# A change to a kernel

A Trainium2 kernel in raw Bass for eight cores. Each change is traced through the code before it is run; then its result is given, and at the end why.

## The inputs

The reference program's inputs, by name, type and shape, before any split over the cores:

~~~text
x: float32 [8, 256, 256]
ctx_2048: float32 [8, 64, 256]
mask_BxS2_ik0: int32 [8, 64]
L0_attn_Wq: float32 [256, 256]
L0_attn_bq: float32 [256]
L0_attn_Wk: float32 [256, 64]
L0_attn_bk: float32 [64]
L0_attn_Wv: float32 [256, 64]
L0_attn_bv: float32 [64]
L0_attn_Wo: float32 [256, 256]
L0_attn_bo: float32 [256]
L0_xattn_Wq: float32 [256, 256]
L0_xattn_bq: float32 [256]
L0_xattn_Wk: float32 [256, 256]
L0_xattn_bk: float32 [256]
L0_xattn_Wv: float32 [256, 256]
L0_xattn_bv: float32 [256]
L0_xattn_Wo: float32 [256, 256]
L0_xattn_bo: float32 [256]
L0_xattn_ln_gamma: float32 [256]
L0_xattn_ln_beta: float32 [256]
L0_xattn_residual_scale: float32 []
L0_ffn_gate_w: float32 [256, 8]
L0_ffn_up_w: float32 [256, 1024]
L0_ffn_down_w: float32 [1024, 256]
L0_ffn_expert_weight: float32 [256, 256]
L0_ffn_ln_gamma: float32 [256]
L0_ffn_ln_beta: float32 [256]
~~~

## The kernel

This version passes the check below. Parts that the changes do not touch are left out, as marked.

~~~python
from contextlib import ExitStack
import concourse.bass as bass
from concourse import mybir
F32 = mybir.dt.float32
F32R = mybir.dt.float32r
BF16 = mybir.dt.bfloat16
I32 = mybir.dt.int32
ALU = mybir.AluOpType
ACT = mybir.ActivationFunctionType
AX = mybir.AxisListType
NCORES = 8
P = 128
T, D = 256, 256
S2 = 64
H, G, DH = 16, 4, 16
R = H // G
NT = T // P
C = D // P
KV = G * DH
QK = D + KV
QKV = D + 2 * KV
PART = QKV // 2
QK_PARTS = (slice(0, PART), slice(PART, QK))
GP = G // 2
HP = H // GP
# ... lines 26 to 39 left out
SCORE_TILES = ([(0, 0, g) for g in range(G)] + [(1, kt, g) for kt in (1, 0) for g in (0, 1)]
               + [(1, kt, g) for kt in (1, 0) for g in (2, 3)])
# ... lines 42 to 52 stand in the diff
        def sb(name, shape, dt=F32):
            return ctx.enter_context(nc.sbuf_tensor(name, shape, dt))
        def bank(name):
            return ctx.enter_context(nc.psum_tensor(name, [P, 512], F32))
# ... lines 57 to 63 stand in the diff
        xwv = sb("xwv", [P, C, D])
        xwo = sb("xwo", [P, C, D])
        weg = sb("weg", [P, C, D + E])
        wup = sb("wup", [P, C, INTER])
        wdn = sb("wdn", [P, J, D])
        weg_hi = sb("weg_hi", [P, C, D + E], F32R)
# ... lines 70 to 76 stand in the diff
        mask_i = sb("mask_i", [P, 1], I32)
        warm = sb("warm", [P, P], BF16)
# ... lines 79 to 92 left out
        def row(name):
            return rows[:, ROWS[name][0]:ROWS[name][1]]
        x_tok = sb("x_tok", [P, NT, D])
# ... lines 96 to 102 stand in the diff
        def q_rows(t, gp):
            columns = slice(KV + HP * DH * gp, KV + HP * DH * (gp + 1))
            return qk_rot[:, t, columns].rearrange("p (h e) -> p h e", e=DH)
        q_stk = sb("q_stk", [P, NT, H, STACK], F32R)
        k_stk = sb("k_stk", [P, NT, G, STACK], F32R)
        v_pad = sb("v_pad", [P, NT, G, 3 * DH])
        qT = sb("qT", [P, G // 2, NT, R * P], F32R)
        kz = sb("kz", [P, G, T], F32R)
# ... lines 111 to 114 left out
        ctxT = sb("ctxT", [P, C, 2 * S2])
        k_bd = sb("k_bd", [P, C, 2 * S2])
# ... lines 117 to 146 left out
        bank_s2 = [bank("bank_s2_0"), bank("bank_s2_1")]
        tile_a = [bank("tile_a_0"), bank("tile_a_1")]
# ... lines 149 to 161 stand in the diff
            return (tile_a[t], tile_b[t], bank_kt, bank_s2[t])[u]
# ... lines 163 to 170 stand in the diff
                             "small_set", "bd_zero", "bd_set")]
        kz_zero = sem("kz_zero")
        bounds_set = sem("bounds_set")
        qkv_done, ctx_done, kT_done, qT_done, smax_done, qmT_done, st_done, pv_done = [
            sem(n) for n in ("qkv_done", "ctx_done", "kT_done", "qT_done", "smax_done", "qmT_done", "st_done",
                             "pv_done")]
        sum_done, y_done, x1T_done, qx_done, sx_done, xsum_done, xpv_done, yx_done = [
            sem(n) for n in ("sum_done", "y_done", "x1T_done", "qx_done", "sx_done", "xsum_done", "xpv_done",
                             "yx_done")]
        x2T_done, up_done, moe_done, down_done = [sem(n) for n in ("x2T_done", "up_done", "moe_done", "down_done")]
        k_hi_done, hi_done, kT_kept, qT_kept, qmT_kept, exp_done, x1T_kept, qx_kept_a = [
            sem(n) for n in ("k_hi_done", "hi_done", "kT_kept", "qT_kept", "qmT_kept", "exp_done", "x1T_kept",
                             "qx_kept_a")]
        kbd_done, xexp_done, x2T_kept, relu_done, moe_kept = [
            sem(n) for n in ("kbd_done", "xexp_done", "x2T_kept", "relu_done", "moe_kept")]
        qk_kept, v_kept, cos_done, rope_done, k_lo_done, lo_done, max_done, vbd_done = [
            sem(n) for n in ("qk_kept", "v_kept", "cos_done", "rope_done", "k_lo_done", "lo_done", "max_done",
                             "vbd_done")]
        rec_done, attn_done, x1_done, qx_kept_v, clip_done, xrec_done, xattn_done, dg_done, x2_done = [
            sem(n) for n in ("rec_done", "attn_done", "x1_done", "qx_kept_v", "clip_done", "xrec_done",
                             "xattn_done", "dg_done", "x2_done")]
        sin_done = sem("sin_done")
        bn_set, ones_set, xwo_set = sem("bn_set"), sem("ones_set"), sem("xwo_set")
        h_done, top_done, route_done, yg_done, out_done = [
            sem(n) for n in ("h_done", "top_done", "route_done", "yg_done", "out_done")]
        src_done = {n: sem(n + "_done") for n in in_sbuf}
        src_done.update(r1=y_done, delta=yx_done)
        bn_done = {n: sem("bn_done_" + n) for n in NORMS}
        mv_done = {n: sem("mv_done_" + n) for n in NORMS}
        rstd_done = {n: sem("rstd_done_" + n) for n in NORMS}
        weg_hi_done, weg_lo_done, wdn_hi_done, wdn_lo_done, xbo_hi_done, xbo_lo_done = [
            sem(n) for n in ("weg_hi_done", "weg_lo_done", "wdn_hi_done", "wdn_lo_done", "xbo_hi_done", "xbo_lo_done")]
        bo_hi_done, bo_lo_done, x2_hi_done, x2_lo_done, h_hi_done, h_lo_done = [
            sem(n) for n in ("bo_hi_done", "bo_lo_done", "x2_hi_done", "x2_lo_done", "h_hi_done", "h_lo_done")]
        rot_done, xbo_done, x1b_done, x2b_done = [sem(n) for n in ("rot_done", "xbo_done", "x1b_done", "x2b_done")]
        causal_done = sem("causal_done")
        block = ctx.enter_context(nc.Block())
        @block.sync
# ... lines 209 to 224 stand in the diff
            sp.dma_start(xwo[:, :, :], chunked(xwo_t)).then_inc(cross_in, 16)
            sp.dma_start(weg[:, :, :], chunked(w_expert_gate)).then_inc(up_in, 16)
            sp.dma_start(wup[:, :, :], chunked(w_up)).then_inc(up_in, 16)
            sp.dma_start(wdn[:, :, :], chunked(w_down)).then_inc(down_in, 16)
            for t in range(NT):
                sp.dma_start(out[0, t * P:(t + 1) * P, :], out_sb[:, t, :])._wait_ge(out_done, t + 1).then_inc(stored, 16)
            sp.wait_ge(stored, 16 * NT)
        @block.gpsimd
        def _(pool):
# ... lines 234 to 241 left out
                               base=0, pattern=[[-1, P]], channel_multiplier=1)._wait_ge(zeros_set, 1)
            pool.affine_select(out=identb[:, :], in_=identb[:, :], compare_op=ALU.not_equal, fill=1.0,
# ... lines 244 to 250 stand in the diff
                dst = rot_s[:, t, columns].rearrange("p (h e) -> p h e", e=DH)
# ... lines 252 to 257 stand in the diff
            def causal(m):
                n = DIAGONALS[m]
                t, kt, g = SCORE_TILES[n]
                tile = probs[:, g, t + kt, :].rearrange("p (r q) -> p r q", q=P)
                pool.affine_select(out=tile, in_=tile, compare_op=ALU.is_ge, fill=0.0, base=0,
# ... lines 263 to 269 stand in the diff
                return pool.tensor_tensor(lo, whole, hi.bitcast(F32), ALU.subtract)
            def xbo_low(t):
                left(xbo_lo[:, t, :], x_bo[:, t, :],
# ... lines 273 to 284 left out
            def plus_beta(dst, src, beta, t, done, dst_done):
                pool.tensor_tensor(dst[:, t, :], src[:, t, :], row(beta),
                                   ALU.add)._wait_ge(done, t + 1).then_inc(dst_done, 1)
            pool.affine_select(out=mask_q[:, :, :], in_=mask_q[:, :, :], compare_op=ALU.is_ge, fill=NEG,
                               base=0, pattern=[[0, R], [-1, P]], channel_multiplier=1).then_inc(masks_set, 1)
            turned(0, 0)
# ... lines 291 to 296 stand in the diff
            causal(0)
            causal(1)
# ... lines 299 to 309 left out
            plus_beta(x1_beta, x1, "x_beta", 0, x1_done, x1b_done)
            down_low(1)
            plus_beta(x1_beta, x1, "x_beta", 1, x1_done, x1b_done)
# ... lines 313 to 316 left out
            plus_beta(x2_beta, x2, "f_beta", 0, x2_done, x2b_done)
# ... lines 318 to 328 left out
            plus_beta(x2_beta, x2, "f_beta", 1, x2_done, x2b_done)
# ... lines 330 to 333 left out
        def _(pe):
            def keep_warm(n, done=None):
                for i in range(n):
                    filler = nc.tensor.matmul(bank_warm[:, 0:P], warm[:, :], warm[:, :], start=True, stop=True)
                    if done is not None and i == 0:
                        filler._wait_ge(done, 1)
            def turn(out_ap, in_ap):
                return nc.tensor.transpose(out_ap, in_ap, ident[:, :])
            def to_features(out_bank, tok, t, done):
                for c in range(C):
                    last = turn(out_bank[:, c * P:(c + 1) * P], tok[:, t, c * P:(c + 1) * P])
# ... lines 345 to 368 stand in the diff
                if t == 0:
                    pe.wait_ge(rounded_set, 1)
# ... lines 371 to 394 left out
            def scores_for_max(n):
                t, gp, first, count = (0, n // 2, 2 * (n % 2), 2) if n < G else (1, (n - G) // R, (n - G) % R, 1)
                if n == 0 or n == G:
                    pe.wait_ge(kT_kept, t + 1)
# ... lines 399 to 408 stand in the diff
                if n == G + 1:
                    pe.wait_ge(qT_kept, 2 * t + 2)
# ... lines 411 to 413 left out
                for i in range(count):
                    r = first + i
                    part = nc.tensor.matmul(blocks[:, 2 * i:2 * i + 2, :], qT[:, gp, t, r * P:(r + 1) * P],
                                            kz[:, 2 * gp:2 * gp + 2, 0:keys], start=(i == 0), stop=False)
                    if i == 0 and max_before[n] is not None:
                        part._wait_ge(max_done, max_before[n] + 1)
                nc.tensor.matmul(blocks[:, :, t * P:(t + 1) * P], identb[:, :], mask_q[:, 0:2 * count, :],
                                 start=False, stop=True).then_inc(smax_done, 1)
            def turn_q_max(t, gp):
# ... lines 423 to 425 left out
                    pe.wait_ge(qmT_kept, 2 * t + gp)
                turn_heads(bank_kt, t, gp, max_done,
# ... lines 428 to 436 stand in the diff
                nc.tensor.matmul(out_bank[:, :], kz[:, g, kt * P:(kt + 1) * P], qT[:, g // 2, t, :], start=True,
                                 stop=True)._wait_ge(qmT_kept, 2 * t + g // 2 + 1).then_inc(st_done, 1)
# ... lines 439 to 449 left out
            def sums(t, kt):
# ... lines 451 to 453 left out
                done, count = (causal_done, G * (t + 1)) if kt == t else (exp_done, 3 * G)
                last = attend(tile_b[t], lambda kt, g: ones_pad, t, kt, done, count)
# ... lines 456 to 461 stand in the diff
            def add_rows(t, hi, lo, done, count):
                nc.tensor.matmul(tile_b[t][:, 0:D], ident_r[:, :], hi, start=True,
                                 stop=False)._wait_ge(done, count)
                nc.tensor.matmul(tile_b[t][:, 0:D], ident_r[:, :], lo, start=False, stop=False)
            def project_rows(t, feat, w, c):
                return nc.tensor.matmul(tile_b[t][:, 0:D], feat[:, t, c, :], w[:, c, :], start=False, stop=(c == C - 1))
# ... lines 468 to 471 left out
            def project_out(t, c):
                if t == 0 and c == 0:
                    pe.wait_ge(attn_o_in, 16)
                project_rows(t, attnT, wo, c)._wait_ge(attn_done, C * t + c + 1).then_inc(y_done, 1)
            def turn_x1(t):
                to_features(tile_a[t], x1, t, x1_done).then_inc(x1T_done, 1)
            def project_xq(t, oc):
                if t == 0 and oc == 0:
                    pe.wait_ge(cross_in, 32)
                for c in range(C):
                    last = nc.tensor.matmul((tile_b, tile_a)[oc][t][:, 0:P], xwq[:, c, oc * P:(oc + 1) * P],
# ... lines 483 to 529 left out
            def turn_x2(t):
                to_features(tile_a[t], x2, t, x2_done).then_inc(x2T_done, 1)
# ... lines 532 to 545 left out
            def ffn_up(t, half):
                if t == 0 and half == 0:
                    pe.wait_ge(up_in, 32)
                for i in range(J // 2):
                    units = slice((half * (J // 2) + i) * P, (half * (J // 2) + i + 1) * P)
                    for c in range(C):
                        last = nc.tensor.matmul((tile_a, tile_b)[half][t][:, i * P:(i + 1) * P], wup[:, c, units],
# ... lines 553 to 556 left out
            def ffn_down_hi(t, quarter):
# ... lines 558 to 560 left out
                for j in (2 * quarter, 2 * quarter + 1):
                    for w in (wdn_hi, wdn_lo):
                        part = nc.tensor.matmul(tile_a[t][:, 0:D], h_hi[:, t, j, :], w[:, j, :],
                                                start=(j == 0 and w is wdn_hi), stop=False)
                        if j == 2 * quarter and w is wdn_hi:
                            part._wait_ge(h_hi_done, 4 * t + quarter + 1)
            def ffn_down_lo(t, quarter):
                for j in (2 * quarter, 2 * quarter + 1):
                    last = nc.tensor.matmul(tile_a[t][:, 0:D], h_lo[:, t, j, :], wdn_hi[:, j, :],
                                            start=False, stop=(j == J - 1))
                    if j == 2 * quarter:
# ... lines 572 to 578 stand in the diff
            project_qkv(1, 1)
            turn_k(0)
# ... lines 581 to 601 left out
            turn_q_max(1, 0)
            scores_for_max(10)
# ... lines 604 to 610 stand in the diff
            sums(0, 0)
            scores(6)
# ... lines 613 to 680 left out
            ffn_down_lo(1, 3)
        @block.scalar
# ... lines 683 to 688 stand in the diff
                     q_rows(t, gp).unsqueeze(2).to_broadcast([P, HP, 2, DH])
                     )._wait_ge(rope_done, 2 * t + gp + 1).then_inc(hi_done, 1)
            def split_k_hi(t):
                copy(k_stk[:, t, :, 0:4 * DH].rearrange("p g (s e) -> p g s e", e=2 * DH)[:, :, :, 0:DH],
                     qk_rot[:, t, 0:KV].rearrange("p (g e) -> p g e", e=DH).unsqueeze(2)
                     .to_broadcast([P, G, 2, DH]))._wait_ge(rope_done, 2 * t + 1).then_inc(k_hi_done, 1)
            def keep_k(t):
# ... lines 696 to 698 left out
                for odd in range(2):
                    rows_g = slice(odd * STACK, (odd + 1) * STACK)
                    last = copy(kz[rows_g, odd:G:2, t * P:(t + 1) * P],
# ... lines 702 to 705 left out
            def keep_q(t, gp):
                copy(qT[:, gp, t, :], bank_q[gp][:, :])._wait_ge(qT_done, 2 * t + gp + 1).then_inc(qT_kept, 1)
            def keep_ctx_keys():
                act.wait_ge(small_set, 1)
                for c in range(C):
                    for odd in range(2):
                        last = nc.scalar.activation(k_bd[:, c, odd * S2:(odd + 1) * S2],
                                                    bank_ctx_k[:, c * S2:(c + 1) * S2], ACT.Identity,
                                                    bias=bk_half[:, odd, c:c + 1], scale=cols[:, 4 + odd:5 + odd])
                        if c == 0 and odd == 0:
                            last._wait_ge(ctx_done, 1)
                last.then_inc(kbd_done, 1)
            def keep_q_max(t, gp):
                copy(qT[:, gp, t, :], bank_kt[:, :])._wait_ge(qmT_done, 2 * t + gp + 1).then_inc(qmT_kept, 1)
# ... lines 720 to 726 left out
            def keep_xq_a(t):
                nc.scalar.activation(qxT[:, t, 0, :], tile_b[t][:, 0:P], ACT.Identity,
                                     bias=cols[:, 0:1])._wait_ge(qx_done, 2 * t + 1).then_inc(qx_kept_a, 1)
            def cross_exps(t, u):
                nc.scalar.activation(sx[:, t, u, :, :].rearrange("p c q -> p (c q)"),
                                     bank_sx(t, u)[:, 0:C * P], ACT.Exp,
                                     scale=SCALE)._wait_ge(sx_done, 4 * t + u + 1).then_inc(xexp_done, 1)
            def relu(t, half):
                nc.scalar.activation(relu_u[:, t, 4 * half:4 * half + 4, :].rearrange("p j q -> p (j q)"),
                                     (tile_a, tile_b)[half][t][:, :],
                                     ACT.Relu)._wait_ge(up_done, 2 * t + half + 1).then_inc(relu_done, 1)
            def xbo_high(t):
                copy(xbo_hi[:, t, :], x_bo[:, t, :])._wait_ge(xbo_done, t + 1).then_inc(xbo_hi_done, 1)
            def bo_high():
                copy(bo_hi[:, :], bo_rs[:, :])._wait_ge(bounds_set, 3).then_inc(bo_hi_done, 1)
            def expert_high():
                copy(weg_hi[:, :, :], weg[:, :, :])._wait_ge(up_in, 32).then_inc(weg_hi_done, 1)
            def down_high(pair):
                copy(wdn_hi[:, 2 * pair:2 * pair + 2, :],
                     wdn[:, 2 * pair:2 * pair + 2, :])._wait_ge(down_in, 16).then_inc(wdn_hi_done, 1)
            def x2_high(t):
                copy(x2T_hi[:, t, :, :], x2T[:, t, :, :])._wait_ge(x2T_kept, t + 1).then_inc(x2_hi_done, 1)
            def square_high(t, quarter):
                units = slice(2 * quarter, 2 * quarter + 2)
                nc.scalar.activation(h_hi[:, t, units, :], relu_u[:, t, units, :],
# ... lines 752 to 772 stand in the diff
            keep_q_max(0, 1)
            expert_high()
# ... lines 775 to 791 left out
            keep_features(x1T, tile_a, 0, x1T_done, x1T_kept)
# ... lines 793 to 797 left out
            keep_features(x1T, tile_a, 1, x1T_done, x1T_kept)
# ... lines 799 to 803 left out
            keep_features(x2T, tile_a, 0, x2T_done, x2T_kept)
# ... lines 805 to 812 left out
            keep_features(x2T, tile_a, 1, x2T_done, x2T_kept)
# ... lines 814 to 818 left out
            square_high(1, 2)
            square_high(1, 3)
# ... lines 821 to 836 stand in the diff
                nc.vector.tensor_tensor(rot_c[:, t, columns].rearrange("p (h e) -> p h e", e=DH), src,
                                        rope[:, t, 0:DH].unsqueeze(1).to_broadcast([P, src.shape[1], DH]),
                                        ALU.mult)._wait_ge(qk_kept, 2 * t + part + 1).then_inc(cos_done, 1)
            def turn_sin(t, part):
                half = DH // 2
                columns = QK_PARTS[part]
                src = qk[:, t, columns].rearrange("p (h e) -> p h e", e=DH)
                nc.vector.tensor_tensor(rot_s[:, t, columns].rearrange("p (h e) -> p h e", e=DH)[:, :, half:DH],
                                        src[:, :, 0:half],
                                        rope[:, t, DH + half:2 * DH].unsqueeze(1)
                                        .to_broadcast([P, src.shape[1], half]),
                                        ALU.mult)._wait_ge(qk_kept, 2 * t + part + 1).then_inc(sin_done, 1)
            def turn_add(t, part):
                dve.wait_ge(rot_done, 2 * t + part + 1)
                dve.wait_ge(sin_done, 2 * t + part + 1)
                columns = QK_PARTS[part]
                nc.vector.tensor_tensor(qk_rot[:, t, columns], rot_c[:, t, columns], rot_s[:, t, columns],
                                        ALU.add)._wait_ge(cos_done, 2 * t + part + 1).then_inc(rope_done, 1)
            def split_k_lo(t):
                nc.vector.tensor_tensor(k_stk[:, t, :, DH:2 * DH],
                                        qk_rot[:, t, 0:KV].rearrange("p (g e) -> p g e", e=DH),
                                        k_stk[:, t, :, 0:DH].bitcast(F32),
                                        ALU.subtract)._wait_ge(k_hi_done, t + 1).then_inc(k_lo_done, 1)
            def split_lo(t, gp):
                heads = slice(HP * gp, HP * (gp + 1))
                nc.vector.tensor_tensor(q_stk[:, t, heads, 2 * DH:3 * DH], q_rows(t, gp),
# ... lines 863 to 869 stand in the diff
                for odd in range(2):
                    keys = slice(odd * S2, (odd + 1) * S2)
                    last = nc.vector.tensor_tensor(v_bd[keys, :, odd * DH:(odd + 1) * DH], v[keys, :, odd, :],
                                                   bv[keys, :, odd, :], ALU.add)
                    if odd == 0:
                        last._wait_ge(ctx_done, 1)
                last.then_inc(vbd_done, 1)
            def row_max(n):
                t = 0 if n < G else 1
                keys = P * (t + 1)
                first, heads = (4 * n, 4) if t == 0 else (2 * (n - G), 2)
                nc.vector.tensor_reduce(q_stk[:, t, first:first + heads, AT_MAX],
                                        max_banks[n][:, :].rearrange("p (r k) -> p r k", k=keys),
                                        AX.X, ALU.max)._wait_ge(smax_done, n + 1).then_inc(max_done, 1)
# ... lines 884 to 891 left out
            def normalize(name, dst, t, done):
                nc.vector.tensor_scalar(dst[:, t, :], rows_of(name, t), mv[name][:, t, 0:1],
                                        rstd[name][:, t:t + 1], ALU.subtract,
                                        ALU.mult)._wait_ge(rstd_done[name], t + 1).then_inc(done, 1)
            def scaled(name, dst, gamma, t, done):
                nc.vector.scalar_tensor_tensor(out=dst[:, t, :], in0=rows_of(name, t),
                                               scalar=mv[name][:, t, 0:1], in1=row(gamma), op0=ALU.subtract,
                                               op1=ALU.mult)._wait_ge(mv_done[name], t + 1).then_inc(done, 1)
            def residual(name, src, base, dst, t, src_done_, base_done, dst_done):
                dve.wait_ge(base_done, t + 1)
                dve.wait_ge(src_done_, t + 1)
                nc.vector.scalar_tensor_tensor(out=dst[:, t, :], in0=src[:, t, :], scalar=rstd[name][:, t:t + 1],
                                               in1=base[:, t, :], op0=ALU.mult,
                                               op1=ALU.add)._wait_ge(rstd_done[name], t + 1).then_inc(dst_done, 1)
            def first_norm(t):
                normalize("r1", x1, t, x1_done)
            def keep_xq_v(t):
                nc.vector.tensor_scalar(qxT[:, t, 1, :], tile_a[t][:, 0:P], cols[:, 1:2], None,
                                        ALU.add)._wait_ge(qx_done, 2 * t + 2).then_inc(qx_kept_v, 1)
            def clip(t, u):
                if t == 0 and u == 0:
                    dve.wait_ge(bounds_set, 2)
                part = sx[:, t, u, :, :].rearrange("p c q -> p (c q)")
                nc.vector.tensor_scalar(part, part, hi_clip[:, 0:1], EXP_LO, ALU.min,
                                        ALU.max)._wait_ge(xexp_done, 4 * t + u + 1).then_inc(clip_done, 1)
            def inverse_sums(c, t):
                nc.vector.reciprocal(rec[:, t, c, :],
                                     tile_b[t][:, c * P:(c + 1) * P])._wait_ge(sum_done, t + 1).then_inc(rec_done, 1)
# ... lines 920 to 922 left out
            def weighted(dst, inverse, c, t, done, inverse_done, dst_done):
                dve.wait_ge(done, t + 1)
                nc.vector.tensor_tensor(dst[:, t, c, :], tile_a[t][:, c * P:(c + 1) * P], inverse[:, t, c, :],
                                        ALU.mult)._wait_ge(inverse_done, C * t + c + 1).then_inc(dst_done, 1)
# ... lines 927 to 932 left out
            def square_units(t, quarter):
                units = slice(2 * quarter, 2 * quarter + 2)
                nc.vector.tensor_tensor(h[:, t, units, :], relu_u[:, t, units, :], relu_u[:, t, units, :],
                                        ALU.mult)._wait_ge(relu_done, 2 * t + quarter // 2 + 1).then_inc(h_done, 1)
            def square_low_v(t, quarter):
                dve.wait_ge(h_hi_done, 4 * t + quarter + 1)
                units = slice(2 * quarter, 2 * quarter + 2)
                nc.vector.tensor_tensor(h_lo[:, t, units, :], h[:, t, units, :], h_hi[:, t, units, :].bitcast(F32),
                                        ALU.subtract)._wait_ge(h_done, 4 * t + quarter + 1).then_inc(h_lo_done, 1)
            def x2_low(t):
                nc.vector.tensor_tensor(x2T_lo[:, t, :, :], x2T[:, t, :, :], x2T_hi[:, t, :, :].bitcast(F32),
                                        ALU.subtract)._wait_ge(x2_hi_done, t + 1).then_inc(x2_lo_done, 1)
            def bo_low():
                nc.vector.tensor_tensor(bo_lo[:, :], bo_rs[:, :], bo_hi[:, :].bitcast(F32),
                                        ALU.subtract)._wait_ge(bo_hi_done, 1).then_inc(bo_lo_done, 1)
            def top_two(t):
                nc.vector.max(top8[:, t, :], moe[:, t, D:D + E])._wait_ge(moe_kept, t + 1).then_inc(top_done, 1)
            def route_weight(t):
                nc.vector.tensor_tensor(route[:, t:t + 1], top8[:, t, 0:1], top8[:, t, 1:2],
                                        ALU.add)._wait_ge(top_done, t + 1).then_inc(route_done, 1)
            def third_sum(t):
                dve.wait_ge(route_done, t + 1)
                nc.vector.scalar_tensor_tensor(out=y3[:, t, :], in0=moe[:, t, 0:D], scalar=route[:, t:t + 1],
                                               in1=tile_a[t][:, 0:D], op0=ALU.mult,
                                               op1=ALU.add)._wait_ge(down_done, t + 1).then_inc(src_done["y3"], 1)
            def third_scaled(t):
                scaled("y3", y3_g, "f_gamma", t, yg_done)
# ... lines 960 to 963 left out
            def bias_halves():
                for odd in range(2):
                    last = nc.vector.tensor_scalar(bk_half[:, odd, :], cols[:, 2:4], cols[:, 4 + odd:5 + odd], None,
                                                   ALU.mult)
                    if odd == 0:
                        last._wait_ge(ctx_in, 64)
# ... lines 970 to 976 stand in the diff
                dve.wait_ge(bounds_set, 2)
                nc.vector.tensor_scalar(xwo_rs[:, :, :], xwo[:, :, :], rs[:, 0:1], None,
                                        ALU.mult)._wait_ge(cross_in, 32).then_inc(xwo_set, 1)
            def scaled_bias():
# ... lines 981 to 986 stand in the diff
            nc.vector.memset(v_pad[:, :, :, :].rearrange("p t g (s e) -> p (t g) s e", e=DH)[:, :, 0:3:2, :], 0.0)
            nc.vector.memset(ones_pad[:, :].rearrange("p (s e) -> p s e", e=DH)[:, 0:3:2, :], 0.0)
            nc.vector.memset(ones_pad[:, DH:2 * DH], 1.0).then_inc(ones_set, 1)
            nc.vector.memset(ones_bd[0:S2, 0:DH], 1.0)
            nc.vector.memset(ones_bd[S2:P, 0:DH], 0.0)
            nc.vector.memset(ones_bd[0:S2, DH:PAIR], 0.0)
            nc.vector.memset(ones_bd[S2:P, DH:PAIR], 1.0).then_inc(bd_set, 1)
            nc.vector.memset(bn[:, :, :, 6:7], TINY)
# ... lines 995 to 1034 stand in the diff
            row_max(7)
            row_max(8)
            row_max(9)
            row_max(10)
            row_max(11)
# ... lines 1040 to 1120 left out
def kernel(**inputs):
    import numpy as np
    from concourse.bass_utils import run_bass_kernel_spmd
    v = {name: np.asarray(a) for name, a in inputs.items()}
    at = {name: v["L0_attn_" + name] for name in ("Wq", "bq", "Wk", "bk", "Wv", "bv", "Wo", "bo")}
    xa = {name: v["L0_xattn_" + name] for name in ("Wq", "bq", "Wk", "bk", "Wv", "bv", "Wo", "bo", "ln_gamma",
                                                   "ln_beta", "residual_scale")}
    ff = {name: v["L0_ffn_" + name] for name in ("gate_w", "up_w", "down_w", "expert_weight", "ln_gamma", "ln_beta")}
    f32 = np.float32
    inv_freq = (f32(1.0) / f32(1000000.0) ** (np.arange(0, DH, 2, dtype=f32) / f32(DH))).astype(f32)
    angle = np.arange(T, dtype=f32)[:, None] * inv_freq[None, :]
    cos, sin = np.cos(angle), np.sin(angle)
    rope = np.concatenate([cos, cos, -sin, sin], axis=1).astype(f32)
# ... lines 1134 to 1142 stand in the diff
        "xwq_t": xa["Wq"].T,
        "xwk_t": xa["Wk"].T,
        "xwv_t": xa["Wv"].T,
        "xwo_t": xa["Wo"].T,
# ... lines 1147 to 1153 stand in the diff
    }
    feeds = []
    for core in range(NCORES):
        ctx_t = v["ctx_2048"][core:core + 1].transpose(0, 2, 1)
# ... lines 1158 to 1164 stand in the diff
        feeds.append({name + "_dram": np.ascontiguousarray(a) for name, a in {**own, **shared}.items()})
    nc = bass.Bass("TRN2", target_bir_lowering=False)
    args = [nc.dram_tensor(name, a.shape, mybir.dt.from_np(a.dtype), kind="ExternalInput").ap()
            for name, a in feeds[0].items()]
    out = nc.dram_tensor("out_dram", (1, T, D), F32, kind="ExternalOutput").ap()
    decoder_layer(nc, *args, out)
    result = run_bass_kernel_spmd(nc, feeds, core_ids=list(range(NCORES)))
    return np.concatenate([r["out_dram"] for r in result.results], axis=0)
~~~

## The check

Each version is built for the chip and then run in the instruction-level simulator with its race detector on. The run must end, and the outputs must be finite and agree with the reference within bounds. A version can fail by a data race, a semaphore race, a deadlock, NaN or inf, wrong values, a read of memory that it has not written, or a refusal by the build. The simulator fills memory that was never written with NaN and refuses most reads of bytes that still belong to an earlier tile.

## Change 1, to the kernel above

~~~diff
--- before.py
+++ after.py
@@ -42,11 +42,13 @@
 DIAGONALS = [n for n, (t, kt, g) in enumerate(SCORE_TILES) if kt == t]
 ROWS = {}
 _at = 0
-for _name, _n in (("bo", D), ("x_bv", D), ("x_bo", D), ("x_gamma", D), ("x_beta", D),
-                  ("f_gamma", D), ("f_beta", D), ("res_scale", 1)):
+for _name, _n in (("x_bv", D), ("x_bo", D), ("res_scale", 1), ("bo", D), ("x_gamma", D), ("x_beta", D),
+                  ("f_gamma", D), ("f_beta", D)):
     ROWS[_name] = (_at, _at + _n)
     _at += _n
 NROWS = _at
+EARLY = ROWS["bo"][0]
+LOW = 32
 def decoder_layer(nc, x, x_w, ctx_t, key_mask, w_o, xwq_t, xwk_t, xwv_t, xwo_t, w_expert_gate,
                   w_up, w_down, b_qkv, rows_in, cols_in, rope_in, out):
     with ExitStack() as ctx:
@@ -57,7 +59,8 @@
         def sem(name):
             return ctx.enter_context(nc.semaphore(name))
         xw = sb("xw", [P, C, T + QKV])
-        xT, wqkv = xw[:, :, 0:T], xw[:, :, T:T + QKV]
+        xT = [xw[:, :, 0:P], xw[:, :, P + QKV:T + QKV]]
+        wqkv = xw[:, :, P:P + QKV]
         wo = sb("wo", [P, C, D])
         xwq = sb("xwq", [P, C, D])
         xwk = sb("xwk", [P, C, D])
@@ -70,7 +73,10 @@
         weg_lo = sb("weg_lo", [P, C, D + E], F32R)
         wdn_hi = sb("wdn_hi", [P, J, D], F32R)
         wdn_lo = sb("wdn_lo", [P, J, D], F32R)
-        bqkv = sb("bqkv", [P, QKV])
+        bias_w = sb("bias_w", [LOW + 1, QKV])
+        bias_r = sb("bias_r", [LOW + 1, QKV], F32R)
+        ones_k = sb("ones_k", [LOW + 1, P], F32R)
+        primed = sb("primed", [P, 1])
         rows = sb("rows", [P, NROWS])
         cols = sb("cols", [P, 6])
         rope = sb("rope", [P, NT, 2 * DH])
@@ -96,7 +102,7 @@
         x_bo = sb("x_bo", [P, NT, D])
         xbo_hi = sb("xbo_hi", [P, NT, D], F32R)
         xbo_lo = sb("xbo_lo", [P, NT, D], F32R)
-        qk = sb("qk", [P, NT, QK])
+        qk = sb("qk", [P, NT, QKV])
         rot_c = sb("rot_c", [P, NT, QK])
         rot_s = sb("rot_s", [P, NT, QK])
         qk_rot = sb("qk_rot", [P, NT, QK])
@@ -149,13 +155,13 @@
         tile_b = [bank("tile_b_0"), bank("tile_b_1")]
         bank_kt = bank("bank_kt")
         bank_warm = bank("bank_warm")
-        qkv_banks = [bank_s2, [tile_a[1], tile_b[1]]]
+        qkv_banks = [[tile_a[1], tile_b[1]], bank_s2]
         bank_q = [tile_a[0], tile_b[0]]
         max_banks = [tile_a[1], tile_b[1]] * 2 + [tile_a[0], tile_b[0], tile_a[1], tile_b[1]] * 2
         max_before = [None, None, 0, 1, None, None, 2, 3, 4, 5, 6, 7]
         exp_banks = bank_s2 * 4 + [tile_a[1], tile_b[1]] + bank_s2
         exp_before = [None, None, 0, 1, 2, 3, 4, 5, None, None, 6, 7]
-        bank_ctx_v, bank_ctx_k = bank_s2
+        bank_ctx_v, bank_ctx_k = bank_warm[:, 0:D], bank_warm[:, D:D + C * S2]
         def rows_of(name, t):
             return tile_b[t][:, 0:D] if name in ("r1", "delta") else in_sbuf[name][:, t, :]
         def bank_sx(t, u):
@@ -163,8 +169,10 @@
         def xsum_bank(t, c):
             return (tile_b[t], bank_s2[t])[c]
         qkv_in = [sem("qkv_in_0"), sem("qkv_in_1")]
-        vec_in, ctx_in, attn_o_in, rows_landed, cross_in, up_in, down_in = [
-            sem(n) for n in ("vec_in", "ctx_in", "attn_o_in", "rows_landed", "cross_in", "up_in", "down_in")]
+        bias_in, rope_in_sb, ctx_in, attn_o_in, early_rows, rows_landed, cross_in, up_in, down_in = [
+            sem(n) for n in ("bias_in", "rope_in_sb", "ctx_in", "attn_o_in", "early_rows", "rows_landed", "cross_in",
+                             "up_in", "down_in")]
+        ones_k_set, bias_hi_done, bias_lo_done = sem("ones_k_set"), sem("bias_hi_done"), sem("bias_lo_done")
         stored = sem("stored")
         warm_set, zeros_set, ident_set, masks_set, rounded_set, stack_set, small_set, bd_zero, bd_set = [
             sem(n) for n in ("warm_set", "zeros_set", "ident_set", "masks_set", "rounded_set", "stack_set",
@@ -209,16 +217,14 @@
         def _(sp):
             def chunked(w):
                 return w.rearrange("(c p) n -> p c n", p=P)
-            for c in range(C):
-                sp.dma_start(xw[:, c, :], x_w[c * P:(c + 1) * P, :]).then_inc(qkv_in[c], 16)
-            sp.dma_start(bqkv[:, :], b_qkv).then_inc(vec_in, 16)
-            sp.dma_start(rope[:, :, :], rope_in.rearrange("(t p) e -> p t e", p=P)).then_inc(vec_in, 16)
-            sp.dma_start(cols[:, :], cols_in).then_inc(ctx_in, 16)
-            sp.dma_start(ctxT[:, :, :], chunked(ctx_t[0])).then_inc(ctx_in, 16)
+            first = P + PART
+            sp.dma_start(xw[:, :, 0:first], chunked(x_w)[:, :, 0:first]).then_inc(qkv_in[0], 16)
+            sp.dma_start(xw[:, :, first:], chunked(x_w)[:, :, first:]).then_inc(qkv_in[1], 16)
             sp.dma_start(xwk[:, :, :], chunked(xwk_t)).then_inc(ctx_in, 16)
             sp.dma_start(xwv[:, :, :], chunked(xwv_t)).then_inc(ctx_in, 16)
-            sp.dma_start(rows[:, :], rows_in).then_inc(rows_landed, 16)
-            sp.dma_start(mask_i[:, :], key_mask).then_inc(rows_landed, 16)
+            sp.dma_start(rows[:, 0:EARLY], rows_in[:, 0:EARLY]).then_inc(early_rows, 16)
+            sp.dma_start(mask_i[:, :], key_mask).then_inc(early_rows, 16)
+            sp.dma_start(rows[:, EARLY:], rows_in[:, EARLY:]).then_inc(rows_landed, 16)
             sp.dma_start(x_tok[:, :, :], chunked(x[0])).then_inc(rows_landed, 16)
             sp.dma_start(wo[:, :, :], chunked(w_o)).then_inc(attn_o_in, 16)
             sp.dma_start(xwq[:, :, :], chunked(xwq_t)).then_inc(cross_in, 16)
@@ -244,7 +250,7 @@
                                base=0, pattern=[[-1, P]], channel_multiplier=1).then_inc(ident_set, 1)
             def turned(t, part):
                 if t == 0 and part == 0:
-                    pool.wait_ge(vec_in, 32)
+                    pool.wait_ge(rope_in_sb, 16)
                 half = DH // 2
                 columns = QK_PARTS[part]
                 src = qk[:, t, columns].rearrange("p (h e) -> p h e", e=DH)
@@ -252,6 +258,10 @@
                 pool.tensor_tensor(dst[:, :, 0:half], src[:, :, half:DH],
                                    rope[:, t, DH:DH + half].unsqueeze(1).to_broadcast([P, src.shape[1], half]),
                                    ALU.mult)._wait_ge(qk_kept, 2 * t + part + 1).then_inc(rot_done, 1)
+            def keep_v(t):
+                pool.tensor_copy(v_pad[:, t, :, DH:2 * DH],
+                                 qk[:, t, QK:QKV].rearrange("p (g e) -> p g e", e=DH)
+                                 )._wait_ge(qk_kept, 2 * t + 2).then_inc(v_kept, 1)
             def inverse_root(name, t):
                 pool.tensor_tensor(rstd[name][:, t:t + 1], mv[name][:, t, 1:2], neghalf[:, :],
                                    ALU.pow)._wait_ge(mv_done[name], t + 1).then_inc(rstd_done[name], 1)
@@ -263,7 +273,7 @@
                                    pattern=[[0, R], [1, P]],
                                    channel_multiplier=-1)._wait_ge(exp_done, n + 1).then_inc(causal_done, 1)
             def x_plus_bias():
-                pool.wait_ge(rows_landed, 48)
+                pool.wait_ge(rows_landed, 32)
                 for t in range(NT):
                     pool.tensor_tensor(x_bo[:, t, :], x_tok[:, t, :], row("bo"), ALU.add).then_inc(xbo_done, 1)
             def left(lo, whole, hi):
@@ -291,6 +301,8 @@
             turned(0, 1)
             turned(1, 0)
             turned(1, 1)
+            keep_v(0)
+            keep_v(1)
             x_plus_bias()
             xbo_low(0)
             xbo_low(1)
@@ -345,24 +357,28 @@
                     if c == 0:
                         last._wait_ge(done, t + 1)
                 return last
+            def bias_qkv(t, part):
+                first = nc.tensor.matmul(qkv_banks[t][part][:, 0:PART], ones_k[:, :],
+                                         bias_r[:, part * PART:(part + 1) * PART], start=True, stop=False)
+                if t == 0 and part == 0:
+                    first._wait_ge(bias_lo_done, 1)
             def project_qkv(t, part):
                 columns = slice(part * PART, (part + 1) * PART)
                 for c in range(C):
-                    last = nc.tensor.matmul(qkv_banks[t][part][:, 0:PART], xT[:, c, t * P:(t + 1) * P],
-                                            wqkv[:, c, columns], start=(c == 0), stop=(c == C - 1))
-                    if t == 0 and part == 0:
-                        last._wait_ge(qkv_in[c], 16)
+                    last = nc.tensor.matmul(qkv_banks[t][part][:, 0:PART], xT[t][:, c, :],
+                                            wqkv[:, c, columns], start=False, stop=(c == C - 1))
+                    if t == 0 and c == 0:
+                        last._wait_ge(qkv_in[part], 16)
                 last.then_inc(qkv_done, 1)
             def project_ctx():
-                pe.wait_ge(ctx_in, 64)
-                pe.wait_ge(qk_kept, 2)
-                pe.wait_ge(v_kept, 1)
                 for oc in range(C):
                     for c in range(C):
-                        nc.tensor.matmul(bank_ctx_k[:, oc * S2:(oc + 1) * S2], xwk[:, c, oc * P:(oc + 1) * P],
+                        part = nc.tensor.matmul(bank_ctx_k[:, oc * S2:(oc + 1) * S2], xwk[:, c, oc * P:(oc + 1) * P],
                                          ctxT[:, c, 0:S2], start=(c == 0), stop=(c == C - 1))
+                        if oc == 0 and c == 0:
+                            part._wait_ge(ctx_in, 64)
                 for c in range(C):
-                    last = nc.tensor.matmul(bank_ctx_v[:, 0:D], ctxT[:, c, :], xwv[:, c, :],
+                    last = nc.tensor.matmul(bank_ctx_v, ctxT[:, c, :], xwv[:, c, :],
                                             start=(c == 0), stop=(c == C - 1))
                 last.then_inc(ctx_done, 1)
             def turn_k(t):
@@ -399,10 +415,6 @@
                     pe.wait_ge(qT_kept, 2 * t + 1)
                 if n == 2:
                     pe.wait_ge(qT_kept, 2 * t + 2)
-                if n < 2:
-                    pe.wait_ge(qk_kept, n + 3)
-                if n == 1:
-                    pe.wait_ge(v_kept, NT)
                 if n == 0:
                     pe.wait_ge(ident_set, 1)
                     pe.wait_ge(masks_set, 1)
@@ -428,9 +440,6 @@
                            (G // 2) * (gp + 1) if t == 0 else G * (gp + 2)).then_inc(qmT_done, 1)
             def scores(n):
                 t, kt, g = SCORE_TILES[n]
-                if n == 0:
-                    pe.wait_ge(vbd_done, 1)
-                    pe.wait_ge(kbd_done, 1)
                 if exp_before[n] is not None:
                     pe.wait_ge(exp_done, exp_before[n] + 1)
                 out_bank = exp_banks[n]
@@ -456,6 +465,8 @@
                 if kt == 0:
                     last.then_inc(sum_done, 1)
             def values(t, kt):
+                if t == 0:
+                    pe.wait_ge(v_kept, NT)
                 last = attend(tile_a[t], lambda kt, g: v_pad[:, kt, g, :], t, kt)
                 if kt == 0:
                     last.then_inc(pv_done, 1)
@@ -572,7 +583,13 @@
                         last._wait_ge(h_lo_done, 4 * t + quarter + 1)
                 if quarter == 3:
                     last.then_inc(down_done, 1)
-            keep_warm(30, warm_set)
+            keep_warm(26, warm_set)
+            pe.wait_ge(ones_k_set, 1)
+            bias_qkv(0, 0)
+            bias_qkv(0, 1)
+            bias_qkv(1, 0)
+            bias_qkv(1, 1)
+            keep_warm(3)
             project_qkv(0, 0)
             project_qkv(0, 1)
             project_qkv(1, 0)
@@ -604,7 +621,8 @@
             scores(3)
             scores_for_max(11)
             scores(4)
-            keep_warm(2)
+            pe.wait_ge(vbd_done, 1)
+            keep_warm(2, kbd_done)
             scores(5)
             keep_warm(1)
             turn_q_max(1, 1)
@@ -683,6 +701,13 @@
         def _(act):
             def copy(out_ap, in_ap):
                 return nc.scalar.activation(out_ap, in_ap, ACT.Copy)
+            def prime():
+                nc.scalar.activation(primed[:, :], warm[:, 0:1], ACT.Exp)._wait_ge(warm_set, 1)
+            def bias_high():
+                copy(bias_r[:, :], bias_w[:, :])._wait_ge(bias_in, 16).then_inc(bias_hi_done, 1)
+            def keep_qkv(t, part):
+                copy(qk[:, t, part * PART:(part + 1) * PART],
+                     qkv_banks[t][part][:, 0:PART])._wait_ge(qkv_done, 2 * t + part + 1).then_inc(qk_kept, 1)
             def split_hi(t, gp):
                 heads = slice(HP * gp, HP * (gp + 1))
                 copy(q_stk[:, t, heads, 0:2 * DH].rearrange("p h (s e) -> p h s e", e=DH),
@@ -752,21 +777,31 @@
                                      ACT.Square)._wait_ge(relu_done, 2 * t + quarter // 2 + 1).then_inc(h_hi_done, 1)
             def keep_expert(t):
                 copy(moe[:, t, :], bank_s2[t][:, 0:D + E])._wait_ge(moe_done, t + 1).then_inc(moe_kept, 1)
+            act.dma_start(bias_w[:, :], b_qkv).then_inc(bias_in, 16)
+            act.dma_start(rope[:, :, :], rope_in.rearrange("(t p) e -> p t e", p=P)).then_inc(rope_in_sb, 16)
+            prime()
+            act.dma_start(ctxT[:, :, :], ctx_t[0].rearrange("(c p) n -> p c n", p=P)).then_inc(ctx_in, 16)
+            act.dma_start(cols[:, :], cols_in).then_inc(ctx_in, 16)
+            bias_high()
+            keep_qkv(0, 0)
+            keep_qkv(0, 1)
             split_k_hi(0)
             split_hi(0, 0)
+            keep_qkv(1, 0)
+            keep_qkv(1, 1)
+            split_hi(0, 1)
             keep_k(0)
-            split_hi(0, 1)
             keep_q(0, 0)
             split_hi(1, 0)
             split_k_hi(1)
+            keep_q(0, 1)
             split_hi(1, 1)
-            keep_q(0, 1)
             keep_ctx_keys()
             keep_q(1, 0)
             keep_k(1)
-            bo_high()
             keep_q(1, 1)
             keep_q_max(0, 0)
+            bo_high()
             xbo_high(0)
             xbo_high(1)
             exps(0)
@@ -821,16 +856,10 @@
             keep_expert(1)
         @block.vector
         def _(dve):
-            def keep_qk(t, part):
-                columns = QK_PARTS[part]
-                nc.vector.tensor_tensor(qk[:, t, columns], qkv_banks[t][part][:, 0:columns.stop - columns.start],
-                                        bqkv[:, columns],
-                                        ALU.add)._wait_ge(qkv_done, 2 * t + part + 1).then_inc(qk_kept, 1)
-            def keep_v(t):
-                nc.vector.tensor_tensor(v_pad[:, t, :, DH:2 * DH],
-                                        qkv_banks[t][1][:, QK - PART:PART].rearrange("p (g e) -> p g e", e=DH),
-                                        bqkv[:, QK:QKV].rearrange("p (g e) -> p g e", e=DH),
-                                        ALU.add).then_inc(v_kept, 1)
+            def bias_low():
+                nc.vector.tensor_tensor(bias_r[LOW:LOW + 1, :], bias_w[LOW:LOW + 1, :],
+                                        bias_r[LOW:LOW + 1, :].bitcast(F32),
+                                        ALU.subtract)._wait_ge(bias_hi_done, 1).then_inc(bias_lo_done, 1)
             def turn_cos(t, part):
                 columns = QK_PARTS[part]
                 src = qk[:, t, columns].rearrange("p (h e) -> p h e", e=DH)
@@ -863,7 +892,7 @@
                                         q_stk[:, t, heads, 0:DH].bitcast(F32),
                                         ALU.subtract)._wait_ge(hi_done, 2 * t + gp + 1).then_inc(lo_done, 1)
             def keep_ctx_values():
-                dve.wait_ge(rows_landed, 48)
+                dve.wait_ge(early_rows, 32)
                 dve.wait_ge(bd_zero, 1)
                 bv = row("x_bv").rearrange("p (m o e) -> p m o e", o=2, e=DH)
                 v = bank_ctx_v[:, 0:D].rearrange("p (m o e) -> p m o e", o=2, e=DH)
@@ -970,7 +999,7 @@
                 last.then_inc(small_set, 1)
             def clip_bounds():
                 nc.vector.tensor_scalar(hi_clip[:, :], mask_i[:, :], 0.5, EXP_HI, ALU.is_gt,
-                                        ALU.mult)._wait_ge(rows_landed, 48).then_inc(bounds_set, 1)
+                                        ALU.mult)._wait_ge(early_rows, 32).then_inc(bounds_set, 1)
                 nc.vector.tensor_scalar(rs[:, :], row("res_scale"), 0.0, RES_MAX, ALU.max,
                                         ALU.min).then_inc(bounds_set, 1)
             def scaled_weights():
@@ -981,6 +1010,9 @@
                 nc.vector.tensor_scalar(bo_rs[:, :], row("x_bo"), rs[:, 0:1], None,
                                         ALU.mult)._wait_ge(bounds_set, 2).then_inc(bounds_set, 1)
             nc.vector.memset(warm[:, :], 0.0).then_inc(warm_set, 1)
+            nc.vector.memset(ones_k[:, :].bitcast(F32), 0.0)
+            nc.vector.memset(ones_k[0:1, :].bitcast(F32), 1.0)
+            nc.vector.memset(ones_k[LOW:LOW + 1, :].bitcast(F32), 1.0).then_inc(ones_k_set, 1)
             nc.vector.memset(kz[0:STACK, 1:G:2, :].bitcast(F32), 0.0)
             nc.vector.memset(kz[STACK:P, 0:G:2, :].bitcast(F32), 0.0).then_inc(kz_zero, 1)
             nc.vector.memset(v_bd[:, :, :], 0.0).then_inc(bd_zero, 1)
@@ -995,40 +1027,35 @@
             nc.vector.memset(bn[:, :, :, 7:8], 0.0)
             nc.vector.memset(bn[:, :, :, 8:9], D * EPS).then_inc(bn_set, 1)
             nc.vector.tensor_copy(ident_r[:, :], ident[:, :])._wait_ge(ident_set, 1).then_inc(rounded_set, 1)
-            dve.wait_ge(vec_in, 32)
-            keep_qk(0, 0)
+            bias_low()
+            dve.wait_ge(rope_in_sb, 16)
+            turn_cos(0, 0)
             turn_sin(0, 0)
-            turn_cos(0, 0)
             turn_add(0, 0)
-            keep_qk(0, 1)
-            keep_v(0)
+            turn_cos(0, 1)
             turn_sin(0, 1)
-            turn_cos(0, 1)
             split_k_lo(0)
             split_lo(0, 0)
-            keep_qk(1, 0)
-            keep_qk(1, 1)
             turn_add(0, 1)
+            turn_cos(1, 0)
             turn_sin(1, 0)
-            turn_cos(1, 0)
-            turn_cos(1, 1)
             split_lo(0, 1)
             turn_add(1, 0)
+            turn_cos(1, 1)
             turn_sin(1, 1)
+            bias_halves()
+            split_lo(1, 0)
+            split_k_lo(1)
             turn_add(1, 1)
-            keep_v(1)
-            split_lo(1, 0)
-            bias_halves()
-            split_k_lo(1)
             split_lo(1, 1)
+            row_max(0)
+            row_max(1)
             clip_bounds()
-            row_max(0)
+            keep_ctx_values()
             scaled_bias()
-            row_max(1)
-            keep_ctx_values()
-            scaled_weights()
             row_max(2)
             row_max(3)
+            scaled_weights()
             row_max(4)
             row_max(5)
             row_max(6)
@@ -1134,9 +1161,11 @@
     even = (np.arange(P) % (2 * DH) < DH).astype(f32)
     by_rank = np.arange(D).reshape(GP, 2, R, DH).transpose(0, 2, 1, 3).reshape(D)
     by_pair = np.arange(D).reshape(G, R // 2, PAIR).transpose(1, 0, 2).reshape(D)
-    row_vectors = np.concatenate([at["bo"], xa["bv"], xa["bo"], xa["ln_gamma"], xa["ln_beta"], ff["ln_gamma"],
-                                  ff["ln_beta"], xa["residual_scale"].reshape(1)])
+    row_vectors = np.concatenate([xa["bv"], xa["bo"], xa["residual_scale"].reshape(1), at["bo"], xa["ln_gamma"],
+                                  xa["ln_beta"], ff["ln_gamma"], ff["ln_beta"]])
     qkv_bias = np.concatenate([at["bk"], at["bq"][by_rank], at["bv"]])
+    bias_rows = np.zeros((LOW + 1, QKV), f32)
+    bias_rows[0] = bias_rows[LOW] = qkv_bias
     w_qkv = np.concatenate([at["Wk"], at["Wq"][:, by_rank], at["Wv"]], axis=1)
     shared = {
         "w_o": at["Wo"][by_pair],
@@ -1147,7 +1176,7 @@
         "w_expert_gate": np.concatenate([ff["expert_weight"], ff["gate_w"]], axis=1),
         "w_up": ff["up_w"],
         "w_down": ff["down_w"],
-        "b_qkv": np.broadcast_to(qkv_bias, (P, QKV)),
+        "b_qkv": bias_rows,
         "rows": np.broadcast_to(row_vectors, (P, NROWS)),
         "cols": np.stack([xa["bq"][:P], xa["bq"][P:], xa["bk"][:P], xa["bk"][P:], even, f32(1.0) - even], axis=1),
         "rope": rope,
@@ -1158,7 +1187,7 @@
         mask = v["mask_BxS2_ik0"][core][:, None]
         own = {
             "x": v["x"][core:core + 1],
-            "x_w": np.concatenate([v["x"][core].T, w_qkv], axis=1),
+            "x_w": np.concatenate([v["x"][core].T[:, 0:P], w_qkv, v["x"][core].T[:, P:T]], axis=1),
             "ctx_t": np.concatenate([ctx_t, ctx_t], axis=2),
             "key_mask": np.concatenate([mask, mask], axis=0),
         }
~~~

### Trace

1. The hunks in order.
- `ROWS`: reordered. `EARLY = ROWS["bo"][0]` = 256+256+1 = 513; `LOW = 32`.
- `xw`: x half 0, then weights, then x half 1. `xT` is now a list.
- `bqkv` goes. `bias_w`, `bias_r`, `ones_k` (33 partitions) and `primed` come. `qk` grows from 320 to 384 columns.
- `qkv_banks` swapped. `bank_ctx_v` and `bank_ctx_k` move from two banks into `bank_warm`.
- Semaphores `bias_in`, `rope_in_sb`, `early_rows`, `ones_k_set`, `bias_hi_done`, `bias_lo_done` replace `vec_in`.
- SP: loads regrouped.
- Pool: rope wait, `keep_v`, `rows_landed` 32.
- PE: `bias_qkv`; `project_qkv` with `start=False`; waits dropped in `project_ctx`, `scores_for_max`, `scores`; waits added in `values` and before `scores(5)`.
- ACT: `prime`, `bias_high`, `keep_qkv`, four DMAs, new order.
- DVE: `bias_low`, three memsets of `ones_k`, new order.
- Host: row vectors, bias rows and `x_w` rearranged.

2. Layout. PART = 192, QK = 320, QKV = 384. `first` = 128+192 = 320, so the first DMA holds x half 0 and weight columns 0:192. The second holds weight columns 192:384 and x half 1 at 512:640. `xT[1]` is `xw[:, :, 512:640]`, which matches the host concatenation. `project_qkv(0,0)` waits on `qkv_in[0]` and (0,1) on `qkv_in[1]`. The t=1 calls come later on the same PE stream, so both loads have landed. Closed.

3. Bias. Row 0 and row 32 carry the bias, and rows 1..31 are zeros. `bias_high` rounds all 33 rows after `bias_in` 16. `bias_low` replaces row 32 by the remainder after `bias_hi_done` 1. Both inputs start on partition 32, so they share a quadrant. The matmul gives hi + lo in every row. `start=True` is issued once in each of four different banks, and the projections then accumulate with `start=False`. `keep_warm(3)` between them clears only `bank_warm`. Values are right.

4. Who sets `ones_k`? The lines are `nc.vector.memset(ones_k[:, :].bitcast(F32), 0.0)`, then `memset(ones_k[0:1, :]..., 1.0)`, then `memset(ones_k[LOW:LOW + 1, :]..., 1.0).then_inc(ones_k_set, 1)`. PE waits for the last. The first writes partitions 0..32, and the second and third overwrite partitions 0 and 32. No wait stands between them. Is queue order enough for write after write? The Trainium skill's VectorE page says the drain between ops is a start-to-start gap and not a data-visibility fence; its measured cases are reads after writes, and for two writes it gives no guarantee. The kernel's own `v_bd` is zeroed on DVE with `then_inc(bd_zero, 1)`, and DVE itself waits `dve.wait_ge(bd_zero, 1)` before overwriting parts of it. `ones_bd` is set by four disjoint memsets. This pair is therefore an unordered overlapping write; it stays open as a probable race.

5. The context banks. Before, v used `bank_s2[0]` and k used `bank_s2[1]`. Now columns 0:256 and 256:384 of one 2 KiB bank hold both. The accumulation groups in `project_ctx` run one after another, so a later start clears only finished groups' bits. The values survive.

6. Who reads that bank? `keep_ctx_keys` on ACT reads `bank_ctx_k` and waits for `small_set` and `ctx_done` 1. `keep_ctx_values` on DVE reads `bank_ctx_v` and waits for `early_rows`, `bd_zero` and `ctx_done` 1. Are the two ordered by the work before them? On DVE, `split_lo(1,1)` needs `hi_done` 4, from `split_hi(1,1)` on ACT, the instruction just before `keep_ctx_keys`. DVE then runs `row_max(0)`, `row_max(1)`, `clip_bounds` and `keep_ctx_values`. `row_max(1)` needs `smax_done` 2, whose printed waits for ACT are `kT_kept` 1 and `qT_kept` 1, both met by ACT work ahead of `keep_ctx_keys`. Nothing printed makes DVE wait for `kbd_done`, nor ACT for `vbd_done`. The Trainium skill's PSUM page says any two engines on one bank and quadrant collide, reads against reads included and at disjoint columns too. A possible bank conflict, found unordered.

7. Fillers write `bank_warm[:, 0:P]`, which overlaps the context values. The added `pe.wait_ge(vbd_done, 1)` and `keep_warm(2, kbd_done)` guard the filler before `scores(5)`. Whether a filler stands between `project_ctx` and that point lies in left-out lines, so nothing is claimed.

8. Dropped waits. `scores_for_max(1)` writes `tile_b[1]`, read by `keep_qkv(0,1)`. The wait is gone, but `qT_kept` 1 comes from `keep_q(0,0)`, later on ACT, a strict FIFO. The same holds for `tile_a[1]`. `scores(0)` writes `bank_s2` after `qmT_kept` 1, later still than `keep_qkv(1,1)`. This closes if a later ACT increment covers earlier ACT instructions, as the counters of `qk_kept` themselves presuppose.

9. `keep_v` on Pool reads SBUF `qk[:, t, 320:384]` after `qk_kept` 2 and 4, legal for Pool. `values` waits `v_kept` 2 at t = 0. The zero columns of `v_pad` were covered by `v_kept` while DVE made it; now `vbd_done`, a later DVE increment that PE awaits before `scores(5)`, covers them. Closed.

10. Row loads. DVE no longer waits for `rows_landed` itself, yet `scaled` reads `row("x_gamma")`. For r1 the path runs Pool `rows_landed` 32, `xbo_done`, `xbo_hi_done`, PE `add_rows`, `y_done`, then DVE. The gamma reads come after it. `ctx_in` still totals 64: cols, ctxT, xwk and xwv. `rows_landed` totals 32.

11. Deadlock. `vbd_done` needs `row_max(1)` only; `scores_for_max(11)` already needs `max_done` 8, which DVE reaches after `keep_ctx_values`. `bo_high` needs `bounds_set` 3 from `scaled_bias`, which needs nothing of ACT's later work. `split_lo`, `split_hi` and `turn_add` alternate without a cycle: `hi_done` 2 follows `rope_done` 2, and `rope_done` 3 follows `hi_done` 2. No cycle appears in the printed lines.

12. Weighing. Values, counts and order hold. Two places lack an order: the overlapping `ones_k` memsets, met first and on every schedule, and the ACT and DVE reads of one PSUM bank. Both are of the same kind. The forecast is a data race, first at `ones_k`. The doubt is whether the detector accepts same-engine write order and lets the two reads pass.

Verdict before the run: it fails with a data race (chance of passing: 30 in 100).

### Result

The version failed with a data race.

~~~text
RaceCondition: Single-core race (core 0)
WRITE(ones_k) without proper synchronization with prior op WRITE(ones_k) which is DVE instruction #2, but this WRITE is only synchronized with DVE instructions through #0.
Prior Instruction I-676 : DVE Memset out=[dt.float32@ones_k_set:[[128, 33], [1, 128]]] mode=Const constant=0 
Current Instruction I-677 : DVE Memset out=[dt.float32@ones_k_set:[[128, 1], [1, 128]]] mode=Const constant=1065353216 
~~~

## Trying a fix

Step 4 found this fault. I-676 is the zeroing of 33 partitions, DVE #2; I-677 writes 1.0 into `ones_k[0:1, :]`, known ordered only through #0. The `LOW` memset repeats the slip. Zero bias rows make one all-ones write enough; step 6's bank overlap also gets a wait.

~~~diff
--- before.py
+++ after.py
@@ -894,4 +894,5 @@
             def keep_ctx_values():
                 dve.wait_ge(early_rows, 32)
+                dve.wait_ge(kbd_done, 1)
                 dve.wait_ge(bd_zero, 1)
                 bv = row("x_bv").rearrange("p (m o e) -> p m o e", o=2, e=DH)
@@ -1011,7 +1012,5 @@
                                         ALU.mult)._wait_ge(bounds_set, 2).then_inc(bounds_set, 1)
             nc.vector.memset(warm[:, :], 0.0).then_inc(warm_set, 1)
-            nc.vector.memset(ones_k[:, :].bitcast(F32), 0.0)
-            nc.vector.memset(ones_k[0:1, :].bitcast(F32), 1.0)
-            nc.vector.memset(ones_k[LOW:LOW + 1, :].bitcast(F32), 1.0).then_inc(ones_k_set, 1)
+            nc.vector.memset(ones_k[:, :].bitcast(F32), 1.0).then_inc(ones_k_set, 1)
             nc.vector.memset(kz[0:STACK, 1:G:2, :].bitcast(F32), 0.0)
             nc.vector.memset(kz[STACK:P, 0:G:2, :].bitcast(F32), 0.0).then_inc(kz_zero, 1)
~~~

One memset leaves no overlapping write, and `ones_k_set` still reaches 1. Rows 1 to 31 of `bias_r` are zeros, so their ones add nothing. The new `kbd_done` wait could close a cycle, but `keep_ctx_keys` needs only `bias_halves`, the context product and `keep_q(0, 1)`, and no printed line puts these behind `row_max(2)`. The remaining risk is a second fault in the regrouped loads or the dropped waits, partly behind left-out lines. Chance of passing: 80 in 100.

The patched version passed the check.

The run confirms that one all-ones memset clears the message and keeps the values within bounds; the patched version was not run on a chip. The overwrite is gone, so the fault is cured, but `ones_k` now relies on the host's zeros in rows 1 to 31 of `bias_rows`. The `kbd_done` wait keeps the two context reads apart, as the bank rule of step 6 asks on a chip; no run tested it alone, so whether the check needs it is not known. The try named too few needs of `keep_ctx_keys`: on ACT it also follows `split_hi(1, 1)`, which waits for `turn_add(1, 1)`. That stands before `keep_ctx_values` on DVE, so it closes no cycle.

## Why change 1 failed

The deciding rule is the detector's, as the message shows: a DVE write over bytes that DVE itself wrote earlier needs a wait or an explicit drain between the two, and queue order does not count. Before the change there was no `ones_k`: DVE added `bqkv`, which one DMA filled, so no such overwrite existed.

Whether a chip would lose the ones is not settled. The Trainium skill's VectorE page denies that the drain is a visibility fence, but its measured cases are reads after writes. It also says that the next op waits for the pipe to empty, but that an op which is not held starts earlier; by its model the second memset, whose output starts in the same quadrant as the first one's, is not held.

The trace in hindsight. The cause was reached: step 4 found the pair with no wait between them, and the result settles, for the detector, its open question on same-engine writes.

Step 6's second place, ACT's and DVE's reads of one bank, is ordered in the patched version, where `keep_ctx_values` waits for `kbd_done`; whether the detector would have reported it was not run. Step 7 rested on left-out lines. Step 8 closed on a condition: ACT's strict FIFO and a later increment covering earlier ones. The patched version also leaves those waits out, which supports it for the simulator only. Step 11 covered only printed lines, and its "`row_max(1)` only" is too narrow: `keep_ctx_values` also waits for `early_rows`, `bd_zero` and `ctx_done`. The patched version ran to its end with one wait more. Step 12 calls its two places the same kind, which is false: the first is a write over a write of the same bytes, the second two reads at disjoint columns, a bank collision on a chip and no data race.

To carry over. When a change fills an SBUF buffer on one engine and then overwrites part of it there, look for a wait that covers the fill, or an explicit drain, between the two, or ask whether one write would do. When two results move into one PSUM bank, check that their readers on different engines are ordered.
